# Q and K projected together in one pass, with the Q halves copied to the upper partitions by SBUF-to-SBUF DMA

A Trainium2 kernel in raw Bass, reviewed for correctness before it was run.

## The reference

~~~python
import numpy as np
import jax
import jax.numpy as jnp
def _softmax(x, axis=-1):
    return jax.nn.softmax(x, axis=axis)
def _gelu(x):
    return jax.nn.gelu(x, approximate=True)
def _silu(x):
    return jax.nn.silu(x)
def _sigmoid(x):
    return jax.nn.sigmoid(x)
def _layernorm(x, axis=-1, eps=1e-05):
    m = jnp.mean(x, axis=axis, keepdims=True)
    v = jnp.var(x, axis=axis, keepdims=True)
    return (x - m) / jnp.sqrt(v + eps)
def _scatter_add(tgt, idx, src, axis=0):
    return tgt.at[idx].add(src)
def _segment_sum(src, seg, n):
    return jax.ops.segment_sum(src, seg, n)
kernel_name = 'mk_adj_resnorm_d1_adj_r2_9a4d7a'
def setup_inputs(seed: int=0):
    np.random.seed(seed)
    _w = jnp.asarray
    def _rec_inputs():
        import jax
        import jax.numpy as jnp
        _gk = jax.random.key(seed)
        x = -0.0005207 + 1.001 * jax.random.normal(jax.random.fold_in(_gk, 1), (8, 1024, 64), jnp.float32)
        _a = jax.random.bernoulli(jax.random.fold_in(_gk, 2), 0.0078125, (1024, 1024))
        _a = jnp.logical_or(_a, jnp.swapaxes(_a, -1, -2))
        _a = jnp.logical_or(_a, jnp.eye(1024, dtype=bool))
        _af = _a.astype(jnp.float32)
        _af = _af * jax.random.uniform(jax.random.fold_in(_gk, 3), (1024, 1024), jnp.float32, 0.05, 1)
        adj = _af
        return (x, adj)
    x, adj = _rec_inputs()
    def _L0_gnn_setup():
        import jax, jax.numpy as jnp
        import numpy as np
        B, N, C_IN, C_OUT = (16, 1024, 64, 64)
        key = jax.random.key(seed)
        ks = jax.random.split(key, 7)
        scale = 1.0 / np.sqrt(C_IN)
        return {'x': jax.random.normal(ks[0], (B, N, C_IN), dtype=jnp.float32), 'adj': jax.random.uniform(ks[1], (N, N), dtype=jnp.float32), 'Wq': jax.random.normal(ks[2], (C_OUT, C_IN), dtype=jnp.float32) * scale, 'bq': jax.random.normal(ks[3], (C_OUT,), dtype=jnp.float32) * scale, 'Wk': jax.random.normal(ks[4], (C_OUT, C_IN), dtype=jnp.float32) * scale, 'bk': jax.random.normal(ks[5], (C_OUT,), dtype=jnp.float32) * scale, 'Wv': jax.random.normal(ks[6], (C_OUT, C_IN), dtype=jnp.float32) * scale}
    _L0_gnn_all = _L0_gnn_setup()
    _L0_gnn_in = {k: v for k, v in _L0_gnn_all.items() if k in ('Wq', 'bq', 'Wk', 'bk', 'Wv')}
    del _L0_gnn_all
    return {'x': x, 'adj': adj, 'L0_gnn_Wq': _L0_gnn_in['Wq'], 'L0_gnn_bq': _L0_gnn_in['bq'], 'L0_gnn_Wk': _L0_gnn_in['Wk'], 'L0_gnn_bk': _L0_gnn_in['bk'], 'L0_gnn_Wv': _L0_gnn_in['Wv']}
def reference(x, adj, L0_gnn_Wq, L0_gnn_bq, L0_gnn_Wk, L0_gnn_bk, L0_gnn_Wv):
    import jax
    import jax.numpy as jnp
    def _L0_gnn_ref(x, adj, Wq, bq, Wk, bk, Wv):
        import jax, jax.numpy as jnp
        import numpy as np
        B, N, C_IN, C_OUT = (16, 1024, 64, 64)
        Q = jnp.einsum('bnc,oc->bno', x, Wq) + bq
        K = jnp.einsum('bnc,oc->bno', x, Wk) + bk
        V = jnp.einsum('bnc,oc->bno', x, Wv)
        score = jnp.einsum('bnc,bmc->bnm', Q, K)
        score = jax.nn.softmax(score, axis=1)
        score = jnp.einsum('bnm,mc->bnc', score, adj)
        out = jnp.einsum('bnm,bmc->bnc', score, V)
        return out
    x = _layernorm(x + _L0_gnn_ref(x, adj, L0_gnn_Wq, L0_gnn_bq, L0_gnn_Wk, L0_gnn_bk, L0_gnn_Wv), axis=-1)
    return x
_drawn_inputs = setup_inputs
def setup_inputs(seed=0):
    import zlib
    import numpy as np
    out = dict(_drawn_inputs(seed))
    spreads = {}
    factors = {}
    for name, (base, spread) in spreads.items():
        noise = np.random.default_rng([zlib.crc32(name.encode()), seed]).standard_normal(out[name].shape)
        drawn = base * np.exp(spread * noise) if base else spread * noise
        out[name] = jnp.asarray(drawn.astype(out[name].dtype))
    for name, factor in factors.items():
        out[name] = (out[name] * factor).astype(out[name].dtype)
    return out
~~~

## The kernel before

This version passed the check below.

~~~python
from contextlib import ExitStack
import concourse.bass as bass
from concourse import mybir
F32 = mybir.dt.float32
F32R = mybir.dt.float32r
ALU = mybir.AluOpType
ACT = mybir.ActivationFunctionType
AX_X = mybir.AxisListType.X
B, N, C = 8, 1024, 64
P = 128
NCH = N // P
BANK = 512
HALVES = N // BANK
STEPS = NCH // 2
EPS = 1e-5
SCORE_BUFS = 2
Y_BANKS = 2
RAW_ADJ = 2
ADJ_BUFS = 2
HEAD = 2
LOOPED = B - HEAD - 2
LAST = B - 1
HALF_K = NCH // HALVES
def bits(ap):
    return ap.bitcast(F32)
def gnn_resnorm_kernel(nc: bass.Bass, xT, xn, adjT, w_all, out):
    ctx = ExitStack()
    with ctx:
        def sb(name, shape, dt=F32):
            return ctx.enter_context(nc.sbuf_tensor(name, shape, dt))
        def pb(name, shape):
            return ctx.enter_context(nc.psum_tensor(name, shape, F32))
        def sem(name):
            return ctx.enter_context(nc.semaphore(name))
        weights = sb("weights", [P, 3 * P + 2])
        w_raw = weights[:, 0:2 * P].rearrange("p (w c) -> p w c", w=2)
        wv = weights[:, 2 * P:3 * P]
        bias = weights[:, 3 * P:3 * P + 2]
        w_high = sb("w_high", [P, 2, P], F32R)
        w_low = sb("w_low", [P, 2, P], F32R)
        x_raw = sb("x_raw", [P, N])
        x_split = sb("x_split", [P, N], F32R)
        q_high = sb("q_high", [P, 2, N], F32R)
        q_low = sb("q_low", [P, 2, N], F32R)
        k_split = sb("k_split", [P, 2, N], F32R)
        x_nodes = sb("x_nodes", [P, NCH, B * C])
        xn_high = sb("xn_high", [P, NCH, B * C], F32R)
        xn_low = sb("xn_low", [P, NCH, B * C], F32R)
        adj_raw = sb("adj_raw", [P, RAW_ADJ, NCH * P])
        adj_high = sb("adj_high", [P, ADJ_BUFS, NCH * P], F32R)
        adj_low = sb("adj_low", [P, ADJ_BUFS, NCH * P], F32R)
        ax = sb("ax", [P, NCH, B * C])
        ax_scaled = sb("ax_scaled", [P, 2, NCH, C])
        probs = sb("probs", [P, 2, NCH, N])
        neg_max = sb("neg_max", [P, 2, NCH])
        sums = sb("sums", [P, 2, NCH])
        recip = sb("recip", [P, 2, NCH])
        agg = sb("agg", [P, N])
        y = sb("y", [P, NCH, C])
        cent = sb("cent", [P, NCH, C])
        normed = sb("normed", [P, NCH, C])
        stats = sb("stats", [P, NCH, 6])
        moments = sb("moments", [P, NCH, 2])
        var_eps = sb("var_eps", [P, NCH])
        rstd = sb("rstd", [P, NCH])
        neg_half = sb("neg_half", [P, NCH])
        start_mark = sb("start_mark", [P, 16])
        scores = [pb(f"scores{i}", [P, N]) for i in range(SCORE_BUFS)]
        acc = pb("acc", [P, N])
        misc = pb("misc", [P, N])
        xn_split = [sem(f"xn_split{i}") for i in range(4)]
        last_aggregated = [sem(f"last_aggregated{i}") for i in range(HALVES)]
        last_copied = [sem(f"last_copied{i}") for i in range(HALVES)]
        last_mixed = [sem(f"last_mixed{i}") for i in range(HALVES)]
        last_added = [sem(f"last_added{i}") for i in range(HALVES)]
        last_stats = [sem(f"last_stats{i}") for i in range(HALVES)]
        last_moments = [sem(f"last_moments{i}") for i in range(HALVES)]
        last_var = [sem(f"last_var{i}") for i in range(HALVES)]
        last_deviation = [sem(f"last_deviation{i}") for i in range(HALVES)]
        last_rstd = [sem(f"last_rstd{i}") for i in range(HALVES)]
        last_centered = [sem(f"last_centered{i}") for i in range(HALVES)]
        last_normalized = [sem(f"last_normalized{i}") for i in range(HALVES)]
        w_landed = sem("w_landed")
        x_landed = sem("x_landed")
        xn_landed = [sem(f"xn_landed{i}") for i in range(4)]
        adj_landed = [sem(f"adj_landed{i}") for i in range(RAW_ADJ)]
        out_stored = sem("out_stored")
        q_projected = sem("q_projected")
        k_projected = sem("k_projected")
        scores_ready = sem("scores_ready")
        ax_ready = sem("ax_ready")
        aggregated = sem("aggregated")
        mixed = sem("mixed")
        w_rounded = sem("w_rounded")
        x_rounded = sem("x_rounded")
        xn_rounded = [sem(f"xn_rounded{i}") for i in range(4)]
        adj_rounded = sem("adj_rounded")
        q_rounded = sem("q_rounded")
        k_rounded = sem("k_rounded")
        exp_done = sem("exp_done")
        agg_copied = sem("agg_copied")
        w_split = sem("w_split")
        q_split = sem("q_split")
        k_split_done = sem("k_split_done")
        max_done = sem("max_done")
        ax_copied = sem("ax_copied")
        recip_done = sem("recip_done")
        residual_added = sem("residual_added")
        stats_done = sem("stats_done")
        moments_done = sem("moments_done")
        var_done = sem("var_done")
        rstd_done = sem("rstd_done")
        constant_set = sem("constant_set")
        x_split_done = sem("x_split_done")
        adj_split = sem("adj_split")
        ax_divided = sem("ax_divided")
        centered = sem("centered")
        normalized = sem("normalized")
        XN_PARTS = len(xn_landed)
        XN_K = NCH // XN_PARTS
        FROM_ONE = (k_split_done, residual_added, agg_copied, scores_ready, mixed, centered,
                    aggregated, normalized, out_stored)
        def after(count):
            return count + 1
        def exp_count(batch, chunks):
            return batch * NCH + (chunks + SCORE_BUFS)
        def ax_count(group):
            return group + (1 + Y_BANKS)
        def half_k(h):
            return slice(h * HALF_K, (h + 1) * HALF_K)
        block = ctx.enter_context(nc.Block())
        @block.sync
        def _(sp):
            def load_x(batch):
                for half in range(2):
                    sp.dma_start(x_raw[half * C:(half + 1) * C, :], xT[batch]).then_inc(x_landed, 16)
            def load_adj(j):
                if j >= RAW_ADJ:
                    sp.wait_ge(adj_split, j - RAW_ADJ + 1)
                sp.dma_start(adj_raw[:, j % RAW_ADJ, :], adjT[j]).then_inc(adj_landed[j % RAW_ADJ], 16)
            load_x(0)
            for part in range(XN_PARTS):
                ks = slice(part * XN_K, (part + 1) * XN_K)
                sp.dma_start(x_nodes[:, ks, :], xn[:, ks, :]).then_inc(xn_landed[part], 16)
            for j in range(NCH):
                load_adj(j)
                x_ahead = {1: 1, 3: 2, 5: 3}.get(j)
                if x_ahead:
                    sp.wait_ge(x_split_done, x_ahead)
                    load_x(x_ahead)
            def store(b):
                sp.wait_ge(normalized, after(b + 1))
                sp.dma_start(out[b], normed[:, :, :]).then_inc(out_stored, 16)
            with sp.Fori(0, LOOPED // 2) as i:
                for par in range(2):
                    b = i * 2 + par
                    sp.wait_ge(x_split_done, b + HEAD + 2)
                    load_x(b + HEAD + 2)
                    store(b)
            for b in range(LOOPED, LAST):
                store(b)
            for h in range(HALVES):
                sp.wait_ge(last_normalized[h], 1)
                sp.dma_start(out[LAST][:, h * HALF_K * C:(h + 1) * HALF_K * C],
                             normed[:, half_k(h), :]).then_inc(out_stored, 16)
            sp.wait_ge(out_stored, after(16 * (LAST + HALVES)))
        @block.tensor
        def _(pe):
            def project(batch, w, into):
                pe.wait_ge(x_split_done, batch + 1)
                for h in range(HALVES):
                    if w == 0:
                        pe.wait_ge(k_split_done, after(batch * HALVES))
                        done = q_projected
                    else:
                        if into is misc:
                            pe.wait_ge(q_split, batch * HALVES + (h + 1))
                        done = k_projected
                    cols = slice(h * BANK, (h + 1) * BANK)
                    nc.tensor.matmul(into[:, cols], w_high[:, w, :], x_split[:, cols],
                                     start=True, stop=False)
                    nc.tensor.matmul(into[:, cols], w_low[:, w, :], x_split[:, cols],
                                     start=False, stop=True).then_inc(done, 1)
            def score(batch, par, u):
                if u == 0:
                    pe.wait_ge(q_split, batch * HALVES + HALVES)
                    pe.wait_ge(k_split_done, after(batch * HALVES + HALVES))
                for s in range(2):
                    j = 2 * u + s
                    pe.wait_ge(exp_done, exp_count(batch, j + 1 - SCORE_BUFS))
                    for h in range(HALVES):
                        cols = slice(h * BANK, (h + 1) * BANK)
                        keys = k_split[:, par, j * P:(j + 1) * P]
                        nc.tensor.matmul(scores[s][:, cols], keys, q_high[:, par, cols],
                                         start=True, stop=False)
                        last = nc.tensor.matmul(scores[s][:, cols], keys, q_low[:, par, cols],
                                                start=False, stop=True)
                    last.then_inc(scores_ready, 1)
            def adj_times_x(group, u):
                pe.wait_ge(adj_split, group + 1)
                if group < Y_BANKS:
                    pe.wait_ge(k_split_done, after(group + 1))
                pe.wait_ge(ax_copied, group + 1)
                rows = acc[:, (u % Y_BANKS) * BANK:(u % Y_BANKS + 1) * BANK]
                a, b = adj_high[:, u % ADJ_BUFS, :], adj_low[:, u % ADJ_BUFS, :]
                for k in range(NCH):
                    if group == 0 and k % XN_K == 0:
                        pe.wait_ge(xn_split[k // XN_K], 1)
                    ms = slice(k * P, (k + 1) * P)
                    nc.tensor.matmul(rows, a[:, ms], xn_high[:, k, :], start=(k == 0), stop=False)
                    nc.tensor.matmul(rows, a[:, ms], xn_low[:, k, :], start=False, stop=False)
                    last = nc.tensor.matmul(rows, b[:, ms], xn_high[:, k, :], start=False,
                                            stop=(k == NCH - 1))
                last.then_inc(ax_ready, 1)
            def aggregate(b, par, u, into):
                if u == 0:
                    pe.wait_ge(ax_divided, b + 1)
                    pe.wait_ge(exp_done, exp_count(b, NCH))
                    if into is acc:
                        pe.wait_ge(agg_copied, after(b))
                for h in range(HALVES):
                    for s in range(2):
                        last = nc.tensor.matmul(
                            into[s * C:(s + 1) * C, h * BANK:(h + 1) * BANK],
                            ax_scaled[:, par, 2 * u + s, :],
                            probs[:, par, 2 * u + s, h * BANK:(h + 1) * BANK],
                            start=(u == 0), stop=(u == STEPS - 1))
                    if into is not acc and u == STEPS - 1:
                        last.then_inc(last_aggregated[h], 1)
                if into is acc:
                    last.then_inc(aggregated, 1)
            def mix(ks, done):
                for k in ks:
                    last = nc.tensor.matmul(misc[:, k * P:(k + 1) * P], agg[:, k * P:(k + 1) * P],
                                            wv, start=True, stop=True)
                last.then_inc(done, 1)
            pe.wait_ge(w_split, 1)
            project(0, 0, misc)
            project(0, 1, acc)
            score(0, 0, 0)
            for b in range(HEAD):
                for u in range(STEPS):
                    adj_times_x(b * STEPS + u, u)
                    if u == 0:
                        project(b + 1, 0, misc)
                    if u == 1:
                        project(b + 1, 1, misc)
                    ahead = b * STEPS + u + 1
                    if ahead < HEAD * STEPS - 1:
                        score(ahead // STEPS, ahead // STEPS, ahead % STEPS)
            score(HEAD - 1, HEAD - 1, STEPS - 1)
            pe.wait_ge(ax_copied, ax_count(NCH - 1))
            def batch(b, par, scoring, projecting):
                for u in range(STEPS):
                    aggregate(b, par, u, acc)
                    if projecting and u == 0:
                        pe.wait_ge(residual_added, after(b))
                        project(b + HEAD + 1, 0, misc)
                    if projecting and u == 2:
                        project(b + HEAD + 1, 1, misc)
                    if scoring:
                        score(b + HEAD, par, u)
                if projecting:
                    pe.wait_ge(k_split_done, after((b + HEAD + 2) * HALVES))
                else:
                    pe.wait_ge(residual_added, after(b))
                pe.wait_ge(agg_copied, after(b + 1))
                mix(range(NCH), mixed)
            with pe.Fori(0, LOOPED // 2) as i:
                for par in range(2):
                    batch(i * 2 + par, par, True, True)
            for b in range(LOOPED, LAST - 1):
                batch(b, b % 2, b + HEAD < B, b + HEAD + 1 < B)
            for u in range(STEPS):
                aggregate(LAST - 1, (LAST - 1) % 2, u, acc)
            for u in range(STEPS):
                aggregate(LAST, LAST % 2, u, scores[0])
                if u == 1:
                    pe.wait_ge(residual_added, after(LAST - 1))
                    pe.wait_ge(agg_copied, after(LAST))
                    mix(range(NCH), mixed)
            pe.wait_ge(residual_added, after(LAST))
            for h in range(HALVES):
                pe.wait_ge(last_copied[h], 1)
                mix(range(h * HALF_K, (h + 1) * HALF_K), last_mixed[h])
        @block.scalar
        def _(act):
            act.dma_start(weights[:, :], w_all).then_inc(w_landed, 16)
            def round_x(batch):
                act.wait_ge(x_landed, batch * 32 + 32)
                if not isinstance(batch, int) or batch > 0:
                    act.wait_ge(k_projected, batch * HALVES)
                nc.scalar.activation(x_split[:, :], x_raw[:, :], ACT.Copy).then_inc(x_rounded, 1)
            def round_q(batch, par):
                for h in range(HALVES):
                    cols = slice(h * BANK, (h + 1) * BANK)
                    act.wait_ge(q_projected, batch * HALVES + (h + 1))
                    if not isinstance(batch, int) or batch > 1:
                        act.wait_ge(scores_ready, after((batch - 1) * NCH))
                    nc.scalar.activation(q_high[:, par, cols], misc[:, cols], ACT.Identity,
                                         bias=bias[:, 0:1]).then_inc(q_rounded, 1)
            def round_k(batch, par, source):
                for h in range(HALVES):
                    cols = slice(h * BANK, (h + 1) * BANK)
                    act.wait_ge(k_projected, batch * HALVES + (h + 1))
                    nc.scalar.activation(k_split[:, par, cols], source[:, cols], ACT.Identity,
                                         bias=bias[:, 1:2]).then_inc(k_rounded, 1)
            def round_xn(part):
                act.wait_ge(xn_landed[part], 16)
                ks = slice(part * XN_K, (part + 1) * XN_K)
                nc.scalar.activation(xn_high[:, ks, :], x_nodes[:, ks, :], ACT.Copy).then_inc(xn_rounded[part], 1)
            def round_adj(group):
                act.wait_ge(adj_landed[group % RAW_ADJ], 16 * (group // RAW_ADJ + 1))
                act.wait_ge(ax_copied, group + 1)
                nc.scalar.activation(adj_high[:, group % ADJ_BUFS, :], adj_raw[:, group % RAW_ADJ, :],
                                     ACT.Copy).then_inc(adj_rounded, 1)
            def exps(batch, par, u, aggregating=None):
                if aggregating is not None:
                    act.wait_ge(aggregated, after(aggregating * STEPS + (u + 1)))
                for s in range(2):
                    j = 2 * u + s
                    act.wait_ge(max_done, batch * NCH + (j + 1))
                    nc.scalar.activation(probs[:, par, j, :], scores[s][:, :], ACT.Exp,
                                         bias=neg_max[:, par, j:j + 1],
                                         accum_out=sums[:, par, j:j + 1]).then_inc(exp_done, 1)
            act.wait_ge(w_landed, 16)
            nc.scalar.activation(w_high[:, :, :], w_raw, ACT.Copy).then_inc(w_rounded, 1)
            round_x(0)
            round_xn(0)
            round_q(0, 0)
            round_xn(2)
            round_k(0, 0, acc)
            round_xn(3)
            round_adj(0)
            exps(0, 0, 0)
            round_adj(1)
            round_x(1)
            for b in range(HEAD):
                for u in range(STEPS):
                    if b * STEPS + u + 2 < NCH:
                        round_adj(b * STEPS + u + 2)
                    if u == 0:
                        round_q(b + 1, (b + 1) % 2)
                    if u == 1:
                        round_k(b + 1, (b + 1) % 2, misc)
                    if u == 2:
                        round_x(b + 2)
                    ahead = b * STEPS + u + 1
                    if ahead < HEAD * STEPS - 1:
                        exps(ahead // STEPS, ahead // STEPS, ahead % STEPS)
            exps(HEAD - 1, HEAD - 1, STEPS - 1)
            def batch(b, par, scoring, projecting, splitting):
                for u in range(STEPS):
                    if u == STEPS - 1:
                        act.wait_ge(aggregated, after(b * STEPS + STEPS))
                        act.wait_ge(mixed, after(b))
                        nc.scalar.activation(agg[:, :], acc[:, :], ACT.Copy).then_inc(agg_copied, 1)
                    if projecting and u == 0:
                        round_q(b + HEAD + 1, 1 - par)
                    if projecting and u == 2:
                        round_k(b + HEAD + 1, 1 - par, misc)
                    if splitting and u == 3:
                        round_x(b + HEAD + 2)
                    if scoring:
                        exps(b + HEAD, par, u, b)
            with act.Fori(0, LOOPED // 2) as i:
                for par in range(2):
                    batch(i * 2 + par, par, True, True, True)
            for b in range(LOOPED, LAST):
                batch(b, b % 2, b + HEAD < B, b + HEAD + 1 < B, b + HEAD + 2 < B)
            act.wait_ge(last_aggregated[0], 1)
            act.wait_ge(mixed, after(LAST))
            nc.scalar.activation(agg[:, 0:BANK], scores[0][:, 0:BANK], ACT.Copy).then_inc(last_copied[0], 1)
            for h in range(HALVES):
                act.wait_ge(last_var[h], 1)
                nc.scalar.activation(rstd[:, half_k(h)], var_eps[:, half_k(h)],
                                     ACT.Sqrt).then_inc(last_deviation[h], 1)
        @block.vector
        def _(dve):
            starts = [exp_done] * SCORE_BUFS + [ax_copied] * Y_BANKS + list(FROM_ONE)
            for n, semaphore in enumerate(starts):
                nc.vector.memset(start_mark[:, n:n + 1], 0.0).then_inc(semaphore, 1)
            def split_q(batch, par):
                for h in range(HALVES):
                    cols = slice(h * BANK, (h + 1) * BANK)
                    dve.wait_ge(q_rounded, batch * HALVES + (h + 1))
                    nc.vector.scalar_tensor_tensor(
                        out=q_low[:, par, cols], in0=misc[:, cols], scalar=bias[:, 0:1],
                        in1=bits(q_high[:, par, cols]), op0=ALU.add, op1=ALU.subtract).then_inc(q_split, 1)
            def split_k(batch, par, source):
                for h in range(HALVES):
                    cols = slice(h * BANK, (h + 1) * BANK)
                    dve.wait_ge(k_rounded, batch * HALVES + (h + 1))
                    nc.vector.scalar_tensor_tensor(
                        out=k_split[C:P, par, cols], in0=source[C:P, cols], scalar=bias[C:P, 1:2],
                        in1=bits(k_split[C:P, par, cols]), op0=ALU.add, op1=ALU.subtract).then_inc(k_split_done, 1)
            def maxima(batch, par, u):
                for s in range(2):
                    j = 2 * u + s
                    dve.wait_ge(scores_ready, after(batch * NCH + (j + 1)))
                    nc.vector.tensor_reduce(neg_max[:, par, j:j + 1], scores[s][:, :], AX_X, ALU.max,
                                            negate=True).then_inc(max_done, 1)
            def reciprocals(batch, par):
                dve.wait_ge(exp_done, exp_count(batch, NCH))
                nc.vector.reciprocal(recip[:, par, :], sums[:, par, :]).then_inc(recip_done, 1)
            def residual_and_moments(b):
                dve.wait_ge(mixed, after(b + 1))
                dve.wait_ge(centered, after(b))
                nc.vector.tensor_tensor(y[:, :, :], misc[:, :].rearrange("p (k c) -> p k c", k=NCH)[:, :, 0:C],
                                        x_nodes[:, :, bass.ds(b * C, C)], ALU.add).then_inc(residual_added, 1)
                dve.wait_ge(residual_added, after(b + 1))
                for k in range(NCH):
                    last = nc.vector.bn_stats(stats[:, k, :], y[:, k, :])
                last.then_inc(stats_done, 1)
                dve.wait_ge(stats_done, b + 1)
                nc.vector.memset(start_mark[:, 0:1], 0.0)
                for k in range(NCH):
                    last = nc.vector.bn_aggr(moments[:, k, :], stats[:, k, :])
                last.then_inc(moments_done, 1)
                dve.wait_ge(moments_done, b + 1)
                dve.wait_ge(normalized, after(b))
                nc.vector.tensor_scalar(var_eps[:, :], moments[:, :, 1], EPS, None, ALU.add).then_inc(var_done, 1)
            def split_x(batch):
                dve.wait_ge(x_rounded, batch + 1)
                nc.vector.tensor_tensor(x_split[C:P, :], x_raw[C:P, :], bits(x_split[C:P, :]),
                                        ALU.subtract).then_inc(x_split_done, 1)
            def split_xn(part):
                ks = slice(part * XN_K, (part + 1) * XN_K)
                dve.wait_ge(xn_rounded[part], 1)
                nc.vector.tensor_tensor(xn_low[:, ks, :], x_nodes[:, ks, :], bits(xn_high[:, ks, :]),
                                        ALU.subtract).then_inc(xn_split[part], 1)
            dve.wait_ge(w_rounded, 1)
            nc.vector.tensor_tensor(w_low[:, :, :], w_raw, bits(w_high[:, :, :]), ALU.subtract).then_inc(w_split, 1)
            split_x(0)
            dve.wait_ge(xn_landed[1], 16)
            ks = slice(XN_K, 2 * XN_K)
            nc.vector.tensor_copy(xn_high[:, ks, :], x_nodes[:, ks, :]).then_inc(xn_rounded[1], 1)
            split_xn(1)
            split_q(0, 0)
            split_k(0, 0, acc)
            split_xn(3)
            maxima(0, 0, 0)
            split_x(1)
            for b in range(HEAD):
                for u in range(STEPS):
                    group = b * STEPS + u
                    dve.wait_ge(ax_ready, group + 1)
                    nc.vector.tensor_copy(ax[:, group, :],
                                          acc[:, (u % Y_BANKS) * BANK:(u % Y_BANKS + 1) * BANK]).then_inc(ax_copied, 1)
                    ahead = group + 1
                    if ahead < HEAD * STEPS - 1:
                        maxima(ahead // STEPS, ahead // STEPS, ahead % STEPS)
                    if ahead == HEAD * STEPS - 1:
                        reciprocals(0, 0)
                    if u == 0:
                        split_q(b + 1, (b + 1) % 2)
                    if u == 1:
                        split_k(b + 1, (b + 1) % 2, misc)
                    if u == 2:
                        split_x(b + 2)
            maxima(HEAD - 1, HEAD - 1, STEPS - 1)
            def batch(b, par, scoring, projecting, following):
                if following:
                    reciprocals(b + 1, 1 - par)
                for u in range(STEPS):
                    if scoring:
                        maxima(b + HEAD, par, u)
                    if projecting and u == 0:
                        split_q(b + HEAD + 1, 1 - par)
                    if projecting and u == 2:
                        split_k(b + HEAD + 1, 1 - par, misc)
                residual_and_moments(b)
            with dve.Fori(0, LOOPED // 2) as i:
                for par in range(2):
                    batch(i * 2 + par, par, True, True, True)
            for b in range(LOOPED, LAST):
                batch(b, b % 2, b + HEAD < B, b + HEAD + 1 < B, b + 1 < B)
            dve.wait_ge(last_aggregated[1], 1)
            dve.wait_ge(mixed, after(LAST))
            nc.vector.tensor_copy(agg[:, BANK:N], scores[0][:, BANK:N]).then_inc(last_copied[1], 1)
            dve.wait_ge(centered, after(LAST))
            for h in range(HALVES):
                ks = half_k(h)
                dve.wait_ge(last_mixed[h], 1)
                nc.vector.tensor_tensor(y[:, ks, :], misc[:, :].rearrange("p (k c) -> p k c", k=NCH)[:, ks, 0:C],
                                        x_nodes[:, ks, LAST * C:B * C], ALU.add).then_inc(last_added[h], 1)
                dve.wait_ge(last_added[h], 1)
                for k in range(h * HALF_K, (h + 1) * HALF_K):
                    last = nc.vector.bn_stats(stats[:, k, :], y[:, k, :])
                last.then_inc(last_stats[h], 1)
                dve.wait_ge(last_stats[h], 1)
                for k in range(h * HALF_K, (h + 1) * HALF_K):
                    last = nc.vector.bn_aggr(moments[:, k, :], stats[:, k, :])
                last.then_inc(last_moments[h], 1)
                dve.wait_ge(last_moments[h], 1)
                dve.wait_ge(normalized, after(LAST))
                nc.vector.tensor_scalar(var_eps[:, ks], moments[:, ks, 1], EPS, None, ALU.add).then_inc(last_var[h], 1)
            dve.wait_ge(out_stored, after(16 * LAST))
            for h in range(HALVES):
                ks = half_k(h)
                dve.wait_ge(last_deviation[h], 1)
                nc.vector.reciprocal(recip[:, 0, ks], rstd[:, ks]).then_inc(last_rstd[h], 1)
                dve.wait_ge(last_rstd[h], 1)
                dve.wait_ge(last_centered[h], 1)
                nc.vector.tensor_tensor(normed[:, ks, :], cent[:, ks, :],
                                        recip[:, 0, ks].unsqueeze(2).broadcast_to([P, HALF_K, C]),
                                        ALU.mult).then_inc(last_normalized[h], 1)
        @block.gpsimd
        def _(pool):
            def split_x(batch):
                pool.wait_ge(x_rounded, batch + 1)
                nc.gpsimd.tensor_tensor(x_split[C:P, :], x_raw[C:P, :], bits(x_split[C:P, :]),
                                        ALU.subtract).then_inc(x_split_done, 1)
                pool.wait_ge(x_split_done, batch + 1)
            def divide_ax(b, par):
                pool.wait_ge(recip_done, b + 1)
                nc.gpsimd.tensor_tensor(ax_scaled[:, par, :, :], ax[:, :, bass.ds(b * C, C)],
                                        recip[:, par, :].unsqueeze(2).broadcast_to([P, NCH, C]),
                                        ALU.mult).then_inc(ax_divided, 1)
            def center(b):
                pool.wait_ge(moments_done, b + 1)
                pool.wait_ge(normalized, after(b))
                nc.gpsimd.tensor_tensor(cent[:, :, :], y[:, :, :],
                                        moments[:, :, 0:1].broadcast_to([P, NCH, C]),
                                        ALU.subtract).then_inc(centered, 1)
            def normalize(b):
                pool.wait_ge(var_done, b + 1)
                nc.gpsimd.tensor_tensor(rstd[:, :], var_eps[:, :], neg_half[:, :], ALU.pow).then_inc(rstd_done, 1)
                pool.wait_ge(rstd_done, b + 1)
                pool.wait_ge(centered, after(b + 1))
                pool.wait_ge(out_stored, after(b * 16))
                nc.gpsimd.tensor_tensor(normed[:, :, :], cent[:, :, :],
                                        rstd[:, :].unsqueeze(2).broadcast_to([P, NCH, C]),
                                        ALU.mult).then_inc(normalized, 1)
            nc.gpsimd.memset(neg_half[:, :], -0.5).then_inc(constant_set, 1)
            pool.wait_ge(constant_set, 1)
            for part in range(0, XN_PARTS, 2):
                pool.wait_ge(xn_rounded[part], 1)
                ks = slice(part * XN_K, (part + 1) * XN_K)
                nc.gpsimd.tensor_tensor(xn_low[:, ks, :], x_nodes[:, ks, :], bits(xn_high[:, ks, :]),
                                        ALU.subtract).then_inc(xn_split[part], 1)
            for j in range(NCH):
                pool.wait_ge(adj_rounded, j + 1)
                nc.gpsimd.tensor_tensor(adj_low[:, j % ADJ_BUFS, :], adj_raw[:, j % RAW_ADJ, :],
                                        bits(adj_high[:, j % ADJ_BUFS, :]), ALU.subtract).then_inc(adj_split, 1)
            pool.wait_ge(ax_copied, ax_count(NCH - 1))
            divide_ax(0, 0)
            def batch(b, par, splitting, following):
                if following:
                    pool.wait_ge(aggregated, after(b * STEPS))
                    divide_ax(b + 1, 1 - par)
                if splitting:
                    pool.wait_ge(ax_divided, b + 2)
                    split_x(b + HEAD + 2)
                center(b)
                normalize(b)
            with pool.Fori(0, LOOPED // 2) as i:
                for par in range(2):
                    batch(i * 2 + par, par, True, True)
            for b in range(LOOPED, LAST):
                batch(b, b % 2, b + HEAD + 2 < B, b + 1 < B)
            for h in range(HALVES):
                ks = half_k(h)
                pool.wait_ge(last_moments[h], 1)
                pool.wait_ge(normalized, after(LAST))
                nc.gpsimd.tensor_tensor(cent[:, ks, :], y[:, ks, :],
                                        moments[:, ks, 0:1].broadcast_to([P, HALF_K, C]),
                                        ALU.subtract).then_inc(last_centered[h], 1)
def kernel(x, adj, L0_gnn_Wq, L0_gnn_bq, L0_gnn_Wk, L0_gnn_bk, L0_gnn_Wv):
    import numpy as np
    import concourse.bacc as bacc
    from concourse.bass_utils import run_bass_kernel_spmd
    def laid(a):
        return np.ascontiguousarray(a)
    def twice(a):
        return np.tile(a, (2, 2))
    x, adj = np.asarray(x), np.asarray(adj)
    arrays = {
        "xT": laid(x.transpose(0, 2, 1)),
        "xn": laid(x.reshape(B, NCH, P, C).transpose(2, 1, 0, 3).reshape(P, NCH, B * C)),
        "adjT": laid(adj.reshape(NCH, P, NCH, P).transpose(0, 3, 2, 1).reshape(NCH, P, NCH * P)),
        "w_all": laid(np.hstack([twice(np.asarray(w).T) for w in (L0_gnn_Wq, L0_gnn_Wk, L0_gnn_Wv)]
                                + [np.tile(np.asarray(v).reshape(C, 1), (2, 1)) for v in (L0_gnn_bq, L0_gnn_bk)])),
    }
    nc = bacc.Bacc("TRN2", target_bir_lowering=False, num_devices=1)
    args = [nc.dram_tensor(name, a.shape, mybir.dt.from_np(a.dtype), kind="ExternalInput").ap()
            for name, a in arrays.items()]
    out = nc.dram_tensor("out", (B, P, NCH * C), F32, kind="ExternalOutput").ap()
    gnn_resnorm_kernel(nc, *args, out)
    r = run_bass_kernel_spmd(nc, [arrays], core_ids=[0])
    got = r.results[0]["out"]
    return laid(got.reshape(B, P, NCH, C).transpose(0, 2, 1, 3).reshape(B, N, C))
~~~

## The change

The old kernel projected Q and K separately with duplicated weights, so that each result filled all 128 partitions. The new one stacks Wq and Wk side by side, so a single projection leaves Q in partitions 0–63 of `misc` and K in 64–127, which halves the projection matmuls. K is split in place: its rounded part stays in the upper half and its remainder is written to the lower half. Q's rounded and remainder parts are computed in the lower half and copied to the upper half by `double_q` on the sync queue, which signals the score matmuls through `q_doubled`.

~~~diff
--- before.py
+++ after.py
@@ -31,14 +31,14 @@
         def pb(name, shape):
             return ctx.enter_context(nc.psum_tensor(name, shape, F32))
         def sem(name):
             return ctx.enter_context(nc.semaphore(name))
-        weights = sb("weights", [P, 3 * P + 2])
-        w_raw = weights[:, 0:2 * P].rearrange("p (w c) -> p w c", w=2)
-        wv = weights[:, 2 * P:3 * P]
-        bias = weights[:, 3 * P:3 * P + 2]
-        w_high = sb("w_high", [P, 2, P], F32R)
-        w_low = sb("w_low", [P, 2, P], F32R)
+        weights = sb("weights", [P, 2 * P + 1])
+        w_raw = weights[:, 0:P]
+        wv = weights[:, P:2 * P]
+        bias = weights[:, 2 * P:2 * P + 1]
+        w_high = sb("w_high", [P, P], F32R)
+        w_low = sb("w_low", [P, P], F32R)
         x_raw = sb("x_raw", [P, N])
         x_split = sb("x_split", [P, N], F32R)
         q_high = sb("q_high", [P, 2, N], F32R)
         q_low = sb("q_low", [P, 2, N], F32R)
@@ -83,11 +83,11 @@
         w_landed = sem("w_landed")
         x_landed = sem("x_landed")
         xn_landed = [sem(f"xn_landed{i}") for i in range(4)]
         adj_landed = [sem(f"adj_landed{i}") for i in range(RAW_ADJ)]
+        q_doubled = sem("q_doubled")
         out_stored = sem("out_stored")
-        q_projected = sem("q_projected")
-        k_projected = sem("k_projected")
+        projected = sem("projected")
         scores_ready = sem("scores_ready")
         ax_ready = sem("ax_ready")
         aggregated = sem("aggregated")
         mixed = sem("mixed")
@@ -141,50 +141,62 @@
             load_x(0)
             for part in range(XN_PARTS):
                 ks = slice(part * XN_K, (part + 1) * XN_K)
                 sp.dma_start(x_nodes[:, ks, :], xn[:, ks, :]).then_inc(xn_landed[part], 16)
-            for j in range(NCH):
+            def double_q(batch, par):
+                sp.wait_ge(q_rounded, batch * HALVES + HALVES)
+                sp.dma_start(bits(q_high[C:P, par, :]), bits(q_high[0:C, par, :])).then_inc(q_doubled, 16)
+                sp.wait_ge(q_split, batch * HALVES + HALVES)
+                sp.dma_start(bits(q_low[C:P, par, :]), bits(q_low[0:C, par, :])).then_inc(q_doubled, 16)
+            load_adj(0)
+            load_adj(1)
+            double_q(0, 0)
+            sp.wait_ge(x_split_done, 1)
+            load_x(1)
+            load_adj(2)
+            sp.wait_ge(x_split_done, 2)
+            load_x(2)
+            double_q(1, 1)
+            for j in range(3, 6):
                 load_adj(j)
-                x_ahead = {1: 1, 3: 2, 5: 3}.get(j)
-                if x_ahead:
-                    sp.wait_ge(x_split_done, x_ahead)
-                    load_x(x_ahead)
+            sp.wait_ge(x_split_done, 3)
+            load_x(3)
+            load_adj(6)
+            double_q(2, 0)
+            load_adj(7)
             def store(b):
                 sp.wait_ge(normalized, after(b + 1))
                 sp.dma_start(out[b], normed[:, :, :]).then_inc(out_stored, 16)
             with sp.Fori(0, LOOPED // 2) as i:
                 for par in range(2):
                     b = i * 2 + par
                     sp.wait_ge(x_split_done, b + HEAD + 2)
                     load_x(b + HEAD + 2)
+                    double_q(b + HEAD + 1, 1 - par)
                     store(b)
             for b in range(LOOPED, LAST):
+                if b + HEAD + 1 < B:
+                    double_q(b + HEAD + 1, 1 - b % 2)
                 store(b)
             for h in range(HALVES):
                 sp.wait_ge(last_normalized[h], 1)
                 sp.dma_start(out[LAST][:, h * HALF_K * C:(h + 1) * HALF_K * C],
                              normed[:, half_k(h), :]).then_inc(out_stored, 16)
             sp.wait_ge(out_stored, after(16 * (LAST + HALVES)))
         @block.tensor
         def _(pe):
-            def project(batch, w, into):
+            def project(batch):
                 pe.wait_ge(x_split_done, batch + 1)
+                pe.wait_ge(k_split_done, after(batch * HALVES))
                 for h in range(HALVES):
-                    if w == 0:
-                        pe.wait_ge(k_split_done, after(batch * HALVES))
-                        done = q_projected
-                    else:
-                        if into is misc:
-                            pe.wait_ge(q_split, batch * HALVES + (h + 1))
-                        done = k_projected
                     cols = slice(h * BANK, (h + 1) * BANK)
-                    nc.tensor.matmul(into[:, cols], w_high[:, w, :], x_split[:, cols],
+                    nc.tensor.matmul(misc[:, cols], w_high[:, :], x_split[:, cols],
                                      start=True, stop=False)
-                    nc.tensor.matmul(into[:, cols], w_low[:, w, :], x_split[:, cols],
-                                     start=False, stop=True).then_inc(done, 1)
+                    nc.tensor.matmul(misc[:, cols], w_low[:, :], x_split[:, cols],
+                                     start=False, stop=True).then_inc(projected, 1)
             def score(batch, par, u):
                 if u == 0:
-                    pe.wait_ge(q_split, batch * HALVES + HALVES)
+                    pe.wait_ge(q_doubled, batch * 32 + 32)
                     pe.wait_ge(k_split_done, after(batch * HALVES + HALVES))
                 for s in range(2):
                     j = 2 * u + s
                     pe.wait_ge(exp_done, exp_count(batch, j + 1 - SCORE_BUFS))
@@ -197,10 +209,8 @@
                                                 start=False, stop=True)
                     last.then_inc(scores_ready, 1)
             def adj_times_x(group, u):
                 pe.wait_ge(adj_split, group + 1)
-                if group < Y_BANKS:
-                    pe.wait_ge(k_split_done, after(group + 1))
                 pe.wait_ge(ax_copied, group + 1)
                 rows = acc[:, (u % Y_BANKS) * BANK:(u % Y_BANKS + 1) * BANK]
                 a, b = adj_high[:, u % ADJ_BUFS, :], adj_low[:, u % ADJ_BUFS, :]
                 for k in range(NCH):
@@ -234,18 +244,15 @@
                     last = nc.tensor.matmul(misc[:, k * P:(k + 1) * P], agg[:, k * P:(k + 1) * P],
                                             wv, start=True, stop=True)
                 last.then_inc(done, 1)
             pe.wait_ge(w_split, 1)
-            project(0, 0, misc)
-            project(0, 1, acc)
+            project(0)
             score(0, 0, 0)
             for b in range(HEAD):
                 for u in range(STEPS):
                     adj_times_x(b * STEPS + u, u)
                     if u == 0:
-                        project(b + 1, 0, misc)
-                    if u == 1:
-                        project(b + 1, 1, misc)
+                        project(b + 1)
                     ahead = b * STEPS + u + 1
                     if ahead < HEAD * STEPS - 1:
                         score(ahead // STEPS, ahead // STEPS, ahead % STEPS)
             score(HEAD - 1, HEAD - 1, STEPS - 1)
@@ -254,11 +261,9 @@
                 for u in range(STEPS):
                     aggregate(b, par, u, acc)
                     if projecting and u == 0:
                         pe.wait_ge(residual_added, after(b))
-                        project(b + HEAD + 1, 0, misc)
-                    if projecting and u == 2:
-                        project(b + HEAD + 1, 1, misc)
+                        project(b + HEAD + 1)
                     if scoring:
                         score(b + HEAD, par, u)
                 if projecting:
                     pe.wait_ge(k_split_done, after((b + HEAD + 2) * HALVES))
@@ -288,24 +293,24 @@
             act.dma_start(weights[:, :], w_all).then_inc(w_landed, 16)
             def round_x(batch):
                 act.wait_ge(x_landed, batch * 32 + 32)
                 if not isinstance(batch, int) or batch > 0:
-                    act.wait_ge(k_projected, batch * HALVES)
+                    act.wait_ge(projected, batch * HALVES)
                 nc.scalar.activation(x_split[:, :], x_raw[:, :], ACT.Copy).then_inc(x_rounded, 1)
             def round_q(batch, par):
                 for h in range(HALVES):
                     cols = slice(h * BANK, (h + 1) * BANK)
-                    act.wait_ge(q_projected, batch * HALVES + (h + 1))
+                    act.wait_ge(projected, batch * HALVES + (h + 1))
                     if not isinstance(batch, int) or batch > 1:
                         act.wait_ge(scores_ready, after((batch - 1) * NCH))
-                    nc.scalar.activation(q_high[:, par, cols], misc[:, cols], ACT.Identity,
-                                         bias=bias[:, 0:1]).then_inc(q_rounded, 1)
-            def round_k(batch, par, source):
+                    nc.scalar.activation(q_high[0:C, par, cols], misc[0:C, cols], ACT.Identity,
+                                         bias=bias[0:C, :]).then_inc(q_rounded, 1)
+            def round_k(batch, par):
                 for h in range(HALVES):
                     cols = slice(h * BANK, (h + 1) * BANK)
-                    act.wait_ge(k_projected, batch * HALVES + (h + 1))
-                    nc.scalar.activation(k_split[:, par, cols], source[:, cols], ACT.Identity,
-                                         bias=bias[:, 1:2]).then_inc(k_rounded, 1)
+                    act.wait_ge(projected, batch * HALVES + (h + 1))
+                    nc.scalar.activation(k_split[C:P, par, cols], misc[C:P, cols], ACT.Identity,
+                                         bias=bias[C:P, :]).then_inc(k_rounded, 1)
             def round_xn(part):
                 act.wait_ge(xn_landed[part], 16)
                 ks = slice(part * XN_K, (part + 1) * XN_K)
                 nc.scalar.activation(xn_high[:, ks, :], x_nodes[:, ks, :], ACT.Copy).then_inc(xn_rounded[part], 1)
@@ -323,14 +328,14 @@
                     nc.scalar.activation(probs[:, par, j, :], scores[s][:, :], ACT.Exp,
                                          bias=neg_max[:, par, j:j + 1],
                                          accum_out=sums[:, par, j:j + 1]).then_inc(exp_done, 1)
             act.wait_ge(w_landed, 16)
-            nc.scalar.activation(w_high[:, :, :], w_raw, ACT.Copy).then_inc(w_rounded, 1)
+            nc.scalar.activation(w_high[:, :], w_raw, ACT.Copy).then_inc(w_rounded, 1)
             round_x(0)
             round_xn(0)
             round_q(0, 0)
+            round_k(0, 0)
             round_xn(2)
-            round_k(0, 0, acc)
             round_xn(3)
             round_adj(0)
             exps(0, 0, 0)
             round_adj(1)
@@ -341,9 +346,9 @@
                         round_adj(b * STEPS + u + 2)
                     if u == 0:
                         round_q(b + 1, (b + 1) % 2)
                     if u == 1:
-                        round_k(b + 1, (b + 1) % 2, misc)
+                        round_k(b + 1, (b + 1) % 2)
                     if u == 2:
                         round_x(b + 2)
                     ahead = b * STEPS + u + 1
                     if ahead < HEAD * STEPS - 1:
@@ -356,10 +361,10 @@
                         act.wait_ge(mixed, after(b))
                         nc.scalar.activation(agg[:, :], acc[:, :], ACT.Copy).then_inc(agg_copied, 1)
                     if projecting and u == 0:
                         round_q(b + HEAD + 1, 1 - par)
-                    if projecting and u == 2:
-                        round_k(b + HEAD + 1, 1 - par, misc)
+                    if projecting and u == 1:
+                        round_k(b + HEAD + 1, 1 - par)
                     if splitting and u == 3:
                         round_x(b + HEAD + 2)
                     if scoring:
                         exps(b + HEAD, par, u, b)
@@ -384,16 +389,16 @@
                 for h in range(HALVES):
                     cols = slice(h * BANK, (h + 1) * BANK)
                     dve.wait_ge(q_rounded, batch * HALVES + (h + 1))
                     nc.vector.scalar_tensor_tensor(
-                        out=q_low[:, par, cols], in0=misc[:, cols], scalar=bias[:, 0:1],
-                        in1=bits(q_high[:, par, cols]), op0=ALU.add, op1=ALU.subtract).then_inc(q_split, 1)
-            def split_k(batch, par, source):
+                        out=q_low[0:C, par, cols], in0=misc[0:C, cols], scalar=bias[0:C, :],
+                        in1=bits(q_high[0:C, par, cols]), op0=ALU.add, op1=ALU.subtract).then_inc(q_split, 1)
+            def split_k(batch, par):
                 for h in range(HALVES):
                     cols = slice(h * BANK, (h + 1) * BANK)
                     dve.wait_ge(k_rounded, batch * HALVES + (h + 1))
                     nc.vector.scalar_tensor_tensor(
-                        out=k_split[C:P, par, cols], in0=source[C:P, cols], scalar=bias[C:P, 1:2],
+                        out=k_split[0:C, par, cols], in0=misc[C:P, cols], scalar=bias[C:P, :],
                         in1=bits(k_split[C:P, par, cols]), op0=ALU.add, op1=ALU.subtract).then_inc(k_split_done, 1)
             def maxima(batch, par, u):
                 for s in range(2):
                     j = 2 * u + s
@@ -429,16 +434,16 @@
                 dve.wait_ge(xn_rounded[part], 1)
                 nc.vector.tensor_tensor(xn_low[:, ks, :], x_nodes[:, ks, :], bits(xn_high[:, ks, :]),
                                         ALU.subtract).then_inc(xn_split[part], 1)
             dve.wait_ge(w_rounded, 1)
-            nc.vector.tensor_tensor(w_low[:, :, :], w_raw, bits(w_high[:, :, :]), ALU.subtract).then_inc(w_split, 1)
+            nc.vector.tensor_tensor(w_low[:, :], w_raw, bits(w_high[:, :]), ALU.subtract).then_inc(w_split, 1)
             split_x(0)
             dve.wait_ge(xn_landed[1], 16)
             ks = slice(XN_K, 2 * XN_K)
             nc.vector.tensor_copy(xn_high[:, ks, :], x_nodes[:, ks, :]).then_inc(xn_rounded[1], 1)
             split_xn(1)
             split_q(0, 0)
-            split_k(0, 0, acc)
+            split_k(0, 0)
             split_xn(3)
             maxima(0, 0, 0)
             split_x(1)
             for b in range(HEAD):
@@ -454,9 +459,9 @@
                         reciprocals(0, 0)
                     if u == 0:
                         split_q(b + 1, (b + 1) % 2)
                     if u == 1:
-                        split_k(b + 1, (b + 1) % 2, misc)
+                        split_k(b + 1, (b + 1) % 2)
                     if u == 2:
                         split_x(b + 2)
             maxima(HEAD - 1, HEAD - 1, STEPS - 1)
             def batch(b, par, scoring, projecting, following):
@@ -466,10 +471,10 @@
                     if scoring:
                         maxima(b + HEAD, par, u)
                     if projecting and u == 0:
                         split_q(b + HEAD + 1, 1 - par)
-                    if projecting and u == 2:
-                        split_k(b + HEAD + 1, 1 - par, misc)
+                    if projecting and u == 1:
+                        split_k(b + HEAD + 1, 1 - par)
                 residual_and_moments(b)
             with dve.Fori(0, LOOPED // 2) as i:
                 for par in range(2):
                     batch(i * 2 + par, par, True, True, True)
@@ -571,17 +576,17 @@
     import concourse.bacc as bacc
     from concourse.bass_utils import run_bass_kernel_spmd
     def laid(a):
         return np.ascontiguousarray(a)
-    def twice(a):
-        return np.tile(a, (2, 2))
     x, adj = np.asarray(x), np.asarray(adj)
     arrays = {
         "xT": laid(x.transpose(0, 2, 1)),
         "xn": laid(x.reshape(B, NCH, P, C).transpose(2, 1, 0, 3).reshape(P, NCH, B * C)),
         "adjT": laid(adj.reshape(NCH, P, NCH, P).transpose(0, 3, 2, 1).reshape(NCH, P, NCH * P)),
-        "w_all": laid(np.hstack([twice(np.asarray(w).T) for w in (L0_gnn_Wq, L0_gnn_Wk, L0_gnn_Wv)]
-                                + [np.tile(np.asarray(v).reshape(C, 1), (2, 1)) for v in (L0_gnn_bq, L0_gnn_bk)])),
+        "w_all": laid(np.hstack([
+            np.tile(np.hstack([np.asarray(L0_gnn_Wq).T, np.asarray(L0_gnn_Wk).T]), (2, 1)),
+            np.tile(np.asarray(L0_gnn_Wv).T, (2, 2)),
+            np.hstack([np.asarray(L0_gnn_bq), np.asarray(L0_gnn_bk)]).reshape(P, 1)])),
     }
     nc = bacc.Bacc("TRN2", target_bir_lowering=False, num_devices=1)
     args = [nc.dram_tensor(name, a.shape, mybir.dt.from_np(a.dtype), kind="ExternalInput").ap()
             for name, a in arrays.items()]
~~~

## The check

The check is the build for the chip, then a run in the instruction-level simulator with its race detector on. The run must end, and the outputs must be finite and agree with the reference within bounds. The ways it can end:

A. it passes
B. a data race: two accesses to the same memory (SBUF, PSUM or DRAM) that nothing orders, a PSUM bank conflict among them
C. a semaphore race: a wait that different increments can meet, or an increment or clear that is not ordered with a wait and can change what the wait sees
D. deadlock or hang: instructions wait on each other for ever, whether the build finds the cycle, the simulator stops, or the run times out
E. NaN or inf turns up in an output or on the way
F. wrong values: finite, but they differ from the reference by more than the check allows
G. a read of memory that was never written or still holds another tile's data, or an access out of bounds
H. the build refuses the kernel: no space, an operand or instruction that the hardware rules do not allow, or a check of the builder such as low-precision accumulation
I. the chip stops the program with an error

## The review, before the run

**Layout and numerics: safe.**
- `w_all` is 128+128+1 = 257 columns, matching `[P, 2 * P + 1]`. `bias` holds bq in rows 0–63 and bk in rows 64–127.
- `k_split` now has its low part in rows 0–63 and its high part in rows 64–127. Q is identical in both halves, so the contraction gives the same four products as before.
- `split_k` reads `misc`, `bias` and `k_split` all from partition 64 and writes from partition 0. Its inputs share a quadrant.

**Progress of the sync queue: safe.** `double_q` now sits between loads.
- `double_q(0, 0)` needs only `round_q(0, 0)` and `split_q(0, 0)`, which precede any adj work.
- `double_q(1, 1)` follows `load_adj(2)`, which `round_adj(2)` needs before `round_q(1)`.
- `double_q(2, 0)` follows `load_adj(6)`, and `load_adj(7)` is needed only at the next step.
- In the loop, `store(b)` waits on work later than `split_q(b+3)`. No cycle found.

**`misc`: ordered for writes.** `project` waits `k_split_done >= after(batch * HALVES)`. `split_k` follows `split_q` on the vector engine and follows `round_k`. `mix` waits `after((b + HEAD + 2) * HALVES)`, which covers batch b+3. Without an order between them, ACT's `round_k` and the vector engine's `split_q` may both read one bank. Both are reads, in quadrants 2–3 and 0–1, and the Trainium skill's PSUM page reports different quadrants as clean. A small doubt remains.

**`q_high`, `q_low`, `k_split` reuse: ordered.** `round_q` waits `scores_ready` through batch-2, and the later writes to all three buffers follow from it.

**`projected`, `x_split`, `acc`:** counts are two per batch. `round_x` waits `batch * HALVES`. The dropped `acc` wait is right, since nothing is projected into `acc` now.

**Build:** the copies use `bits()` on both sides, so there is no casting DMA. A check that float32r operands be written as float32r could object.

**`q_doubled`: least trusted.** Every batch puts two DMAs of 16 on this one semaphore, and the tensor engine waits `q_doubled >= batch * 32 + 32` in `score(batch, par, 0)`. This is sound if no DMA of batch+1 can add to it before that wait has passed.
- Batches 0 and 1 hold. `score(0,0,0)` precedes `project(1)`, and `score(1,1,0)` precedes `project(2)`.
- The loop breaks it. `batch(b)` runs `project(b + HEAD + 1)` before `score(b + HEAD, par, 0)`.

Take b = 0. The tensor engine issues `project(3)` and then waits for 96 for batch 2.
- ACT runs `round_q(3, 1)` before `exps(2, 0, 0)`. It needs only `projected` and `scores_ready >= after(16)`, which are the scores of batches 0 and 1.
- `q_rounded` reaches 8, so sync may issue the `q_high` copy of batch 3. Its other wait, `x_split_done >= 4`, was met by the prologue.
- Nobody but the waiting tensor engine ever waits on `q_doubled`. Sync does not wait for its own batch-2 copies.
- So, by the counts alone, 64 + 16 (`q_high`, batch 2) + 16 (`q_high`, batch 3) = 96 reaches the number waited for without the `q_low` copy of batch 2.

Only the second copy of batch 3 is held back, because `split_q(3)` follows `maxima(2, 0, 0)`. The first copy has no link through `maxima`. The Trainium skill's DMA page says DMA completion is not FIFO per issuing engine and advises one semaphore per in-flight slot. In likely timing the batch-2 copies landed long before, so values would be right, but no wait of sync on `q_doubled` establishes the order. The same holds at each later batch through 7.

The other DMA semaphores avoid this. `load_x` waits on `x_split_done`, which follows the `x_landed` wait, and `adj_landed` and `xn_landed` are separate per slot. Alternating two `q_doubled` semaphores by parity would close it.

Chances: A 17%, B 8%, C 62%, D 2%, E 1%, F 2%, G 1%, H 6%, I 1%.

Forecast: C

## The result

The version failed with a semaphore race.

~~~text
SemaphoreRace: SP (I-141) increments semaphore 134:q_doubled from 128 to 144 and is not ordered after PE (I-644)'s wait for it >= 128, which can be met by SP (I-116) (incremented it to 112), SP (I-118) (incremented it to 128) and also by SP (I-118) (incremented it to 128) and this update: on hardware the wait may pass after either.
~~~

## The repair

A later version passed the same check. Against the failing version:

~~~diff
--- before.py
+++ after.py
@@ -84,7 +84,7 @@
         x_landed = sem("x_landed")
         xn_landed = [sem(f"xn_landed{i}") for i in range(4)]
         adj_landed = [sem(f"adj_landed{i}") for i in range(RAW_ADJ)]
-        q_doubled = sem("q_doubled")
+        q_doubled = [sem(f"q_doubled{i}") for i in range(2)]
         out_stored = sem("out_stored")
         projected = sem("projected")
         scores_ready = sem("scores_ready")
@@ -144,9 +144,9 @@
                 sp.dma_start(x_nodes[:, ks, :], xn[:, ks, :]).then_inc(xn_landed[part], 16)
             def double_q(batch, par):
                 sp.wait_ge(q_rounded, batch * HALVES + HALVES)
-                sp.dma_start(bits(q_high[C:P, par, :]), bits(q_high[0:C, par, :])).then_inc(q_doubled, 16)
+                sp.dma_start(bits(q_high[C:P, par, :]), bits(q_high[0:C, par, :])).then_inc(q_doubled[par], 16)
                 sp.wait_ge(q_split, batch * HALVES + HALVES)
-                sp.dma_start(bits(q_low[C:P, par, :]), bits(q_low[0:C, par, :])).then_inc(q_doubled, 16)
+                sp.dma_start(bits(q_low[C:P, par, :]), bits(q_low[0:C, par, :])).then_inc(q_doubled[par], 16)
             load_adj(0)
             load_adj(1)
             double_q(0, 0)
@@ -195,7 +195,7 @@
                                      start=False, stop=True).then_inc(projected, 1)
             def score(batch, par, u):
                 if u == 0:
-                    pe.wait_ge(q_doubled, batch * 32 + 32)
+                    pe.wait_ge(q_doubled[par], (batch - par) * 16 + 32)
                     pe.wait_ge(k_split_done, after(batch * HALVES + HALVES))
                 for s in range(2):
                     j = 2 * u + s
~~~

## Why

**What the message says.** `double_q` puts two copies per batch on one semaphore, each ending in `.then_inc(q_doubled, 16)`. `score` waits for the running total: `pe.wait_ge(q_doubled, batch * 32 + 32)`.

A wait for 128 is therefore batch 3's (3 × 32 + 32). Batches 0 to 2 leave 96. SP I-116 and I-118 raise it to 112 and 128, so they are the `q_high` and `q_low` copies of batch 3. SP I-141, from 128 to 144, is the first copy of batch 4, the `q_high` copy.

**Why I-141 is not ordered after the wait.** On the tensor engine, `batch(1, ...)` runs `project(b + HEAD + 1)`, which is batch 4, before `score(b + HEAD, par, u)`, which is batch 3 and holds the wait. The chain to I-141 branches off before that wait:

- `project(4)` raises `projected`.
- `round_q(4, 0)` on the scalar engine needs `projected` and `scores_ready >= after(24)`. Those 24 scores are of batches 0 to 2, all earlier.
- The sync queue then passes its `q_rounded` wait and starts the `q_high` copy of batch 4. Its other waits, `x_split_done >= 5` and the store of batch 0, also rest on work before the wait.

Nothing in this chain follows the tensor engine's wait. Nor does the sync queue wait for its own copies; `score` is the only code that waits on `q_doubled`. So three increments of 16 may be outstanding on top of 96, and any two of them make 128. The tool prints one such pair, I-118 with I-141, which leaves out I-116. The wait could then pass before batch 3's `q_high` copy has landed.

The second copy of batch 4 is not exposed in this way. It waits on `q_split`, and `split_q(4, 0)` follows `maxima(3, 1, 0)`, which needs scores made after the wait.

**The repair.** It has three hunks and all belong to the fix. `q_doubled` becomes two semaphores, `double_q` increments `q_doubled[par]`, and `score` waits on `q_doubled[par], (batch - par) * 16 + 32`. One parity gains 32 per batch of that parity, so the thresholds are 32, 64, 96, 128 for its four batches.

The next increment on the same semaphore is now the first copy of batch + 2. It needs `round_q(batch + 2)`, which waits `scores_ready >= after((batch + 1) * NCH)`. That includes every score of `batch`, and those matmuls come after the wait in question. The guard `batch > 1` keeps that wait for batch 2 and every later one.

This is a cure. When the wait opens, only the two copies of its own batch can have supplied the last 32. The two copies may still share a semaphore, because the threshold needs both in full.

**What is not settled.** One race is printed. The message names the 128 wait. The run also does not show whether any wrong data was read.

## On a chip

Yes, it could: the Trainium skill's DMA page says that two DMAs in flight on one semaphore can let a wait pass before the earlier one has fully landed, and reports stale partitions from that on trn2. Here the score matmuls would read stale Q rows in partitions 64–127 and give wrong results with no error. How often is not shown. At this wait it needs increments of batch 4's first copy, which on the chip arrive one per DMA engine, to land before the last of batch 3's.

## The review in hindsight

The forecast was right, and so was the cause. The deciding step was to ask who waits on `q_doubled`: "Nobody but the waiting tensor engine ever waits on `q_doubled`. Sync does not wait for its own batch-2 copies." Together with `project(b + HEAD + 1)` standing before `score(b + HEAD, par, u)`, that gives the race. The review also saw that the second copy is held back through `maxima`, which agrees with the tool naming a first copy, and it proposed the repair that was later made.

Two details differ. It worked the case at 96, with batch 3's first copy, while the tool reported the case at 128, with batch 4's; the review did add that later batches are alike. Its sample left the `q_low` copy in flight, and the tool's pair leaves out the `q_high` copy. At the wait for 128, both subsets fit the arithmetic.

"The same holds at each later batch through 7" is loose. The wait for batch 7 has no later increment on the semaphore, so the waits that this pattern exposes end with batch 6.

## What to carry to other kernels

When a transfer becomes a DMA that counts up one semaphore, find the first increment that belongs to the next use and ask whether its chain of waits passes through the consumer's wait. If it branches off earlier, as with work issued ahead for the next batch, and nothing orders it after the increments that the wait counts, any subset of the in-flight increments that adds up to the threshold can open the wait. Use one semaphore per slot in flight, with thresholds counted per slot, then check that reuse of the slot is gated by work done after the wait.
